# First version of the masked target-attention kernel in raw Bass: five hand-synchronised engine programs, software-pipelined over 32 key/value tiles in 4 blocks

A Trainium2 kernel in raw Bass, reviewed for correctness before it was run.

## The reference

~~~python
import numpy as np
import jax
import jax.numpy as jnp
def _softmax(x, axis=-1):
    return jax.nn.softmax(x, axis=axis)
def _gelu(x):
    return jax.nn.gelu(x, approximate=True)
def _silu(x):
    return jax.nn.silu(x)
def _sigmoid(x):
    return jax.nn.sigmoid(x)
def _layernorm(x, axis=-1, eps=1e-05):
    m = jnp.mean(x, axis=axis, keepdims=True)
    v = jnp.var(x, axis=axis, keepdims=True)
    return (x - m) / jnp.sqrt(v + eps)
def _scatter_add(tgt, idx, src, axis=0):
    return tgt.at[idx].add(src)
def _segment_sum(src, seg, n):
    return jax.ops.segment_sum(src, seg, n)
kernel_name = 'mk_rec_standalone_d1_rec_r8_fbc810'
def setup_inputs(seed: int=0):
    np.random.seed(seed)
    _w = jnp.asarray
    def _rec_inputs():
        import jax
        import jax.numpy as jnp
        _rk = jax.random.key(seed)
        r_target_key = -0.00154741 + 1.00114 * jax.random.normal(jax.random.fold_in(_rk, 1), (512, 64), jnp.float32)
        r_item_keys = -0.00010897 + 0.999902 * jax.random.normal(jax.random.fold_in(_rk, 2), (512, 200, 64), jnp.float32)
        r_item_values = 0.000157846 + 1.00013 * jax.random.normal(jax.random.fold_in(_rk, 3), (512, 200, 64), jnp.float32)
        r_mask = jax.random.randint(jax.random.fold_in(_rk, 4), (512, 200), 0, 2, jnp.int32)
        return (r_target_key, r_item_keys, r_item_values, r_mask)
    r_target_key, r_item_keys, r_item_values, r_mask = _rec_inputs()
    def _L0_rec_setup():
        import jax, jax.numpy as jnp
        import numpy as np
        B, L, D = (512, 200, 64)
        key = jax.random.key(seed)
        ks = jax.random.split(key, 7)
        target_key = jax.random.normal(ks[0], (B, D), dtype=jnp.float32)
        item_keys = jax.random.normal(ks[1], (B, L, D), dtype=jnp.float32)
        item_values = jax.random.normal(ks[2], (B, L, D), dtype=jnp.float32)
        mask = jax.random.randint(ks[3], (B, L), 0, 2, dtype=jnp.int32)
        scale = 1.0 / np.sqrt(D)
        W_target = jax.random.uniform(ks[4], (D, D), jnp.float32, -scale, scale)
        W_item = jax.random.uniform(ks[5], (D, D), jnp.float32, -scale, scale)
        W_value = jax.random.uniform(ks[6], (D, D), jnp.float32, -scale, scale)
        return {'target_key': target_key, 'item_keys': item_keys, 'item_values': item_values, 'mask': mask, 'W_target': W_target, 'W_item': W_item, 'W_value': W_value}
    _L0_rec_all = _L0_rec_setup()
    _L0_rec_in = {k: v for k, v in _L0_rec_all.items() if k in ('W_target', 'W_item', 'W_value')}
    del _L0_rec_all
    return {'r_target_key': r_target_key, 'r_item_keys': r_item_keys, 'r_item_values': r_item_values, 'r_mask': r_mask, 'L0_rec_W_target': _L0_rec_in['W_target'], 'L0_rec_W_item': _L0_rec_in['W_item'], 'L0_rec_W_value': _L0_rec_in['W_value']}
def reference(r_target_key, r_item_keys, r_item_values, r_mask, L0_rec_W_target, L0_rec_W_item, L0_rec_W_value):
    import jax
    import jax.numpy as jnp
    def _L0_rec_ref(target_key, item_keys, item_values, mask, W_target, W_item, W_value):
        import jax, jax.numpy as jnp
        import numpy as np
        B, L, D = (512, 200, 64)
        scaler = jnp.float32(D) ** 0.5
        q = target_key @ W_target.T
        k = jnp.einsum('bld,ed->ble', item_keys, W_item)
        v = jnp.einsum('bld,ed->ble', item_values, W_value)
        scores = jnp.einsum('bd,bld->bl', q, k) / scaler
        scores = scores + -100000000.0 * (1.0 - mask.astype(scores.dtype))
        w = jax.nn.softmax(scores, axis=1)
        return jnp.einsum('bl,bld->bd', w, v)
    y = _L0_rec_ref(r_target_key, r_item_keys, r_item_values, r_mask, L0_rec_W_target, L0_rec_W_item, L0_rec_W_value)
    return y
_drawn_inputs = setup_inputs
def setup_inputs(seed=0):
    import zlib
    import numpy as np
    out = dict(_drawn_inputs(seed))
    spreads = {}
    factors = {}
    for name, (base, spread) in spreads.items():
        noise = np.random.default_rng([zlib.crc32(name.encode()), seed]).standard_normal(out[name].shape)
        drawn = base * np.exp(spread * noise) if base else spread * noise
        out[name] = jnp.asarray(drawn.astype(out[name].dtype))
    for name, factor in factors.items():
        out[name] = (out[name] * factor).astype(out[name].dtype)
    return out
~~~

## The kernel

A first version; none has passed the check yet.

The kernel folds W_item into the query and W_value into the final projection, so that keys and values are each streamed once. Each 128-row tile holds 16 users times 8 chunks. Keys are transposed in item pairs and scored against a block-diagonal query, and the softmax maximum and sum are combined across a user's chunks by small matmuls. TensorE delays the second half of each tile's scoring by one step and the value weighting by one block, so that PSUM evacuation, exponentials and weight spreading overlap with its work. On TensorE and VectorE the steps of the first two blocks are unrolled and the rest run in a register loop (ScalarE and GpSimd unroll only the first block), with counting semaphores in place of a scheduler.

~~~python
from contextlib import ExitStack
import concourse.bass as bass
from concourse import mybir
ALU = mybir.AluOpType
ACT = mybir.ActivationFunctionType
F32 = mybir.dt.float32
AX_X = mybir.AxisListType.X
P = 128
CH = 8
TB = P // CH
BT = 8
GT = 4
GB = BT // GT
KILL = -1.0e38
MASKED = 1.0e8
def masked_attention_kernel(nc, target, keys, values, mask, w_target, w_item, w_value, out):
    B, L, D = keys.shape
    JL = L // CH
    NP = (JL + 1) // 2
    NS = 2 * NP
    NT = B // TB
    NBLK = NT // BT
    NPA = (NP + 1) // 2
    NPB = NP - NPA
    UB = BT * TB
    assert 2 * D == P and JL * CH == L and JL % 2 == 1 and NT % BT == 0 and UB == P and B <= 512
    pair_item = [min(2 * k, JL - 2) for k in range(NP)]
    keys_tiled = keys.rearrange("(t b) (c j) d -> t (b c) (j d)", b=TB, c=CH)
    values_tiled = values.rearrange("(t b) (c j) d -> t (b c) (j d)", b=TB, c=CH)
    mask_tiled = mask.rearrange("(t b) (c j) -> (b c) t j", b=TB, c=CH)
    out_blocks = out.rearrange("(n u) d -> n u d", u=UB)
    with ExitStack() as ctx:
        def sb(name, shape, dt=F32):
            return ctx.enter_context(nc.sbuf_tensor(name, shape, dt))
        def psum(name, shape):
            return ctx.enter_context(nc.psum_tensor(name, shape, F32))
        def sem(name):
            return ctx.enter_context(nc.semaphore(name))
        key_ring = sb("key_ring", [P, BT, JL * D])
        value_ring = sb("value_ring", [P, BT, JL * D])
        ident = sb("ident", [P, P])
        own_user = sb("own_user", [P, TB])
        ones = sb("ones", [P, 1])
        target_sb = sb("target_sb", [P, B // P, D])
        w_target_sb = sb("w_target_sb", [D, D])
        w_item_twice = sb("w_item_twice", [D, 2, D])
        w_value_twice = sb("w_value_twice", [D, 2, D])
        target_t = sb("target_t", [D, B])
        w_target_t = sb("w_target_t", [D, D])
        w_value_t = sb("w_value_t", [P, D])
        query_t = sb("query_t", [D, B])
        query_diag = sb("query_diag", [P, NT, 2, TB])
        mask_sb = sb("mask_sb", [P, NT, JL], mask.dtype)
        mask_bias = sb("mask_bias", [P, NT, NS])
        keys_t_a = sb("keys_t_a", [P, NPA * P])
        keys_t_b = sb("keys_t_b", [P, NPB * P])
        picked = sb("picked", [P, NS, TB])
        scores = sb("scores", [P, BT, NS])
        chunk_max = sb("chunk_max", [P, BT])
        user_max = sb("user_max", [GT, TB])
        user_max_rep = sb("user_max_rep", [GT, TB, CH])
        expd = sb("expd", [P, BT, NS])
        exp_sum = sb("exp_sum", [P, BT])
        weights_diag = sb("weights_diag", [P, BT, NS, TB])
        exp_sum_diag = sb("exp_sum_diag", [P, BT, TB])
        context_t = sb("context_t", [P, BT, TB])
        inv_sum = sb("inv_sum", [P, 1])
        result = sb("result", [P, D])
        ps_keys_a = psum("ps_keys_a", [P, 1024])
        ps_keys_b = psum("ps_keys_b", [P, 1024])
        ps_scores = psum("ps_scores", [P, 2, 512])
        ps_context = psum("ps_context", [P, 512])
        ps_misc = psum("ps_misc", [P, 512])
        ps_max_t = ps_misc[0:GT, 0:P]
        ps_max_back = ps_misc[:, P:P + GT]
        ps_sum = ps_misc[:, P + GT:P + GT + 1]
        ps_project = ps_misc[:, 192:192 + D]
        ps_w_target_t = ps_misc[0:D, 256:256 + D]
        ps_w_value_t = ps_misc[:, 320:320 + D]
        ps_target_t = ps_scores[0:D, 0, 0:B]
        ps_query_t = ps_scores[0:D, 1, 0:B]
        ps_query2 = ps_context[:, 0:B]
        context_cols = ps_context[:, 0:BT * 2 * TB].rearrange("p (s j b) -> p s j b", s=BT, j=2)
        s_targets = sem("s_targets")
        s_weights = sem("s_weights")
        s_mask = sem("s_mask")
        s_key = [sem(f"s_key{s}") for s in range(BT)]
        s_value = [sem(f"s_value{s}") for s in range(BT)]
        s_fill = sem("s_fill")
        s_ident = sem("s_ident")
        s_own = sem("s_own")
        s_zeroed = sem("s_zeroed")
        s_small_t = sem("s_small_t")
        s_small_t_copied = sem("s_small_t_copied")
        s_query = sem("s_query")
        s_query_copied = sem("s_query_copied")
        s_query2 = sem("s_query2")
        s_query_diag = sem("s_query_diag")
        s_mask_bias = sem("s_mask_bias")
        s_keys_a = sem("s_keys_a")
        s_keys_b = sem("s_keys_b")
        s_copied_a = sem("s_copied_a")
        s_copied_b = sem("s_copied_b")
        s_scored_a = sem("s_scored_a")
        s_scored_b = sem("s_scored_b")
        s_picked = sem("s_picked")
        s_scores = sem("s_scores")
        s_biased = sem("s_biased")
        s_chunk_max = sem("s_chunk_max")
        s_max_t = sem("s_max_t")
        s_user_max = sem("s_user_max")
        s_user_max_rep = sem("s_user_max_rep")
        s_max_back = sem("s_max_back")
        s_shifted = sem("s_shifted")
        s_exp = sem("s_exp")
        s_exp_sum = sem("s_exp_sum")
        s_spread = sem("s_spread")
        s_weighted = sem("s_weighted")
        s_sum_diag = sem("s_sum_diag")
        s_sum = sem("s_sum")
        s_inv_sum = sem("s_inv_sum")
        s_context = sem("s_context")
        s_project = sem("s_project")
        s_result = sem("s_result")
        s_stored = sem("s_stored")
        block = ctx.enter_context(nc.Block())
        @block.sync
        def _(sp):
            def load_key(i, s, first):
                if not first:
                    sp.wait_ge(s_keys_b, BT * (i - 1) + s + 1)
                sp.dma_start(key_ring[:, s, :], keys_tiled[i * BT + s]).then_inc(s_key[s], 16)
            def load_value(i, s, first):
                if not first:
                    sp.wait_ge(s_weighted, BT * (i - 1) + s + 1)
                sp.dma_start(value_ring[:, s, :], values_tiled[i * BT + s]).then_inc(s_value[s], 16)
            for s in range(BT):
                load_key(0, s, True)
            for s in range(BT):
                load_key(1, s, False)
                load_value(0, s, True)
            with sp.Fori(2, NBLK) as i:
                for s in range(BT):
                    load_key(i, s, False)
                    load_value(i - 1, s, False)
            for s in range(BT):
                load_value(NBLK - 1, s, False)
        @block.gpsimd
        def _(pool):
            nc.gpsimd.memset(ident[:], 0.0).then_inc(s_fill, 1)
            pool.wait_ge(s_fill, 1)
            nc.gpsimd.affine_select(out=ident[:], in_=ident[:], compare_op=ALU.not_equal, fill=1.0, base=0,
                                    pattern=[[-1, P]], channel_multiplier=1).then_inc(s_ident, 1)
            nc.gpsimd.memset(own_user[:], 1.0).then_inc(s_fill, 1)
            pool.wait_ge(s_fill, 2)
            nc.gpsimd.affine_select(out=own_user[:], in_=own_user[:], compare_op=ALU.is_ge, fill=0.0, base=0,
                                    pattern=[[-CH, TB]], channel_multiplier=1).then_inc(s_fill, 1)
            pool.wait_ge(s_fill, 3)
            nc.gpsimd.affine_select(out=own_user[:], in_=own_user[:], compare_op=ALU.is_ge, fill=0.0, base=CH - 1,
                                    pattern=[[CH, TB]], channel_multiplier=-1).then_inc(s_own, 1)
            pool.wait_ge(s_own, 1)
            def spread(i, s, first):
                if s % GT == 0:
                    pool.wait_ge(s_exp, GB * i + s // GT + 1)
                if not first:
                    pool.wait_ge(s_weighted, BT * (i - 1) + s + 1)
                nc.gpsimd.tensor_tensor(
                    weights_diag[:, s], expd[:, s, :].unsqueeze(2).to_broadcast([P, NS, TB]),
                    own_user[:].unsqueeze(1).to_broadcast([P, NS, TB]), ALU.mult).then_inc(s_spread, 1)
            for s in range(BT):
                spread(0, s, True)
            with pool.Fori(1, NBLK) as i:
                for s in range(BT):
                    spread(i, s, False)
        @block.scalar
        def _(act):
            act.dma_start(target_sb[:], target.rearrange("(n p) d -> p n d", p=P)).then_inc(s_targets, 16)
            act.dma_start(w_target_sb[:], w_target).then_inc(s_weights, 16)
            for j in range(2):
                act.dma_start(w_item_twice[:, j], w_item).then_inc(s_weights, 16)
                act.dma_start(w_value_twice[:, j], w_value).then_inc(s_weights, 16)
            act.dma_start(mask_sb[:], mask_tiled).then_inc(s_mask, 16)
            act.wait_ge(s_small_t, 1)
            nc.scalar.copy(target_t[:], ps_target_t).then_inc(s_small_t_copied, 1)
            act.wait_ge(s_query, 1)
            nc.scalar.mul(query_t[:], ps_query_t, float(D) ** -0.5).then_inc(s_query_copied, 1)
            def exponentials(g):
                act.wait_ge(s_shifted, g + 1)
            def step(i, s, first):
                t = BT * i + s
                act.wait_ge(s_keys_a, t + 1)
                if not (first and s == 0):
                    act.wait_ge(s_scored_a, t)
                nc.scalar.copy(keys_t_a[:], ps_keys_a[:, 0:NPA * P]).then_inc(s_copied_a, 1)
                if s == 2 and not first:
                    exp_group(GB * i - 1, GB - 1)
                if s == 2 + GT:
                    exp_group(GB * i, 0)
                act.wait_ge(s_keys_b, t + 1)
                if not (first and s == 0):
                    act.wait_ge(s_scored_b, t)
                nc.scalar.copy(keys_t_b[:], ps_keys_b[:, 0:NPB * P]).then_inc(s_copied_b, 1)
            def exp_group(g, half):
                act.wait_ge(s_shifted, g + 1)
                if half is not None:
                    pass
                rows = slice(half * GT, half * GT + GT)
                nc.scalar.activation(expd[:, rows, :], scores[:, rows, :], ACT.Exp).then_inc(s_exp, 1)
            def store(i):
                act.wait_ge(s_result, i + 1)
                act.dma_start(out_blocks[i], result[:]).then_inc(s_stored, 16)
            for s in range(BT):
                step(0, s, True)
            with act.Fori(1, NBLK) as i:
                for s in range(BT):
                    step(i, s, False)
                store(i - 1)
            exp_group(GB * NBLK - 1, GB - 1)
            store(NBLK - 1)
            act.wait_ge(s_stored, 16 * NBLK)
        @block.vector
        def _(dve):
            nc.vector.memset(ones[:], 1.0).then_inc(s_zeroed, 1)
            nc.vector.memset(query_diag[:], 0.0).then_inc(s_zeroed, 1)
            nc.vector.memset(mask_bias[:], KILL).then_inc(s_zeroed, 1)
            dve.wait_ge(s_small_t, 2)
            nc.vector.tensor_copy(w_target_t[:], ps_w_target_t).then_inc(s_small_t_copied, 1)
            nc.vector.tensor_copy(w_value_t[:], ps_w_value_t).then_inc(s_small_t_copied, 1)
            dve.wait_ge(s_query2, 1)
            dve.wait_ge(s_zeroed, 3)
            for j in range(2):
                half = slice(j * D, j * D + D)
                nc.vector.tensor_copy(query_diag[half, :, j, :],
                                      ps_query2[half, :].rearrange("p (t b) -> p t b", b=TB)).then_inc(s_query_diag, 1)
            dve.wait_ge(s_mask, 16)
            nc.vector.tensor_scalar(mask_bias[:, :, 0:JL - 1], mask_sb[:, :, 0:JL - 1], -1.0, MASKED,
                                    ALU.add, ALU.mult).then_inc(s_mask_bias, 1)
            nc.vector.tensor_scalar(mask_bias[:, :, NS - 1:NS], mask_sb[:, :, JL - 1:JL], -1.0, MASKED,
                                    ALU.add, ALU.mult).then_inc(s_mask_bias, 1)
            dve.wait_ge(s_own, 1)
            dve.wait_ge(s_mask_bias, 2)
            def pick_scores(i, s, first):
                t = BT * i + s
                dve.wait_ge(s_scored_b, t + 1)
                if not (first and s == 0):
                    dve.wait_ge(s_scores, t)
                products = ps_scores[:, s % 2, 0:NS * TB].rearrange("p (n b) -> p n b", b=TB)
                nc.vector.tensor_tensor(picked[:], products, own_user[:].unsqueeze(1).to_broadcast([P, NS, TB]),
                                        ALU.mult).then_inc(s_picked, 1)
                dve.wait_ge(s_picked, t + 1)
                nc.vector.tensor_reduce(scores[:, s, :], picked[:], AX_X, ALU.add).then_inc(s_scores, 1)
            def bias_and_chunk_max(i, h):
                g = GB * i + h
                rows = slice(h * GT, h * GT + GT)
                dve.wait_ge(s_scores, GT * (g + 1))
                nc.vector.tensor_tensor(scores[:, rows, :], scores[:, rows, :],
                                        mask_bias[:, bass.ds(g * GT, GT), :], ALU.add).then_inc(s_biased, 1)
                dve.wait_ge(s_biased, g + 1)
                nc.vector.tensor_reduce(chunk_max[:, rows], scores[:, rows, :], AX_X, ALU.max).then_inc(s_chunk_max, 1)
            def user_maxima(g):
                dve.wait_ge(s_max_t, g + 1)
                nc.vector.tensor_reduce(user_max[:], ps_max_t.rearrange("t (b c) -> t b c", c=CH), AX_X,
                                        ALU.max).then_inc(s_user_max, 1)
                dve.wait_ge(s_user_max, g + 1)
                nc.vector.tensor_copy(user_max_rep[:], user_max[:].unsqueeze(2).to_broadcast([GT, TB, CH])) \
                    .then_inc(s_user_max_rep, 1)
            def shift(g, h):
                rows = slice(h * GT, h * GT + GT)
                dve.wait_ge(s_max_back, g + 1)
                nc.vector.tensor_tensor(scores[:, rows, :], scores[:, rows, :],
                                        ps_max_back.unsqueeze(2).to_broadcast([P, GT, NS]),
                                        ALU.subtract).then_inc(s_shifted, 1)
            def sum_exponentials(g, h):
                rows = slice(h * GT, h * GT + GT)
                dve.wait_ge(s_exp, g + 1)
                nc.vector.tensor_reduce(exp_sum[:, rows], expd[:, rows, :], AX_X, ALU.add).then_inc(s_exp_sum, 1)
                dve.wait_ge(s_exp_sum, g + 1)
                nc.vector.tensor_tensor(exp_sum_diag[:, rows, :], exp_sum[:, rows].unsqueeze(2).to_broadcast([P, GT, TB]),
                                        own_user[:].unsqueeze(1).to_broadcast([P, GT, TB]),
                                        ALU.mult).then_inc(s_sum_diag, 1)
            def finish(i, first):
                dve.wait_ge(s_sum, i + 1)
                if not first:
                    dve.wait_ge(s_result, i)
                nc.vector.reciprocal(inv_sum[:], ps_sum).then_inc(s_inv_sum, 1)
                dve.wait_ge(s_weighted, BT * (i + 1))
                for j in range(2):
                    half = slice(j * D, j * D + D)
                    nc.vector.tensor_copy(context_t[half, :, :], context_cols[half, :, j, :]).then_inc(s_context, 1)
                dve.wait_ge(s_inv_sum, i + 1)
                dve.wait_ge(s_project, i + 1)
                if not first:
                    dve.wait_ge(s_stored, 16 * i)
                nc.vector.tensor_scalar(result[:], ps_project, inv_sum[:, 0:1], None, ALU.mult).then_inc(s_result, 1)
            def step(i, s, first):
                if s == 0 and not first:
                    user_maxima(GB * i - 1)
                if s == GT:
                    user_maxima(GB * i)
                pick_scores(i, s, first)
                if s == 1 and not first:
                    shift(GB * i - 1, GB - 1)
                if s == 1 + GT:
                    shift(GB * i, 0)
                if s == 3 and not first:
                    sum_exponentials(GB * i - 1, GB - 1)
                if s == 3 + GT:
                    sum_exponentials(GB * i, 0)
                if s % GT == GT - 1:
                    bias_and_chunk_max(i, s // GT)
            for s in range(BT):
                step(0, s, True)
            for s in range(BT):
                step(1, s, False)
            finish(0, True)
            with dve.Fori(2, NBLK) as i:
                for s in range(BT):
                    step(i, s, False)
                finish(i - 1, False)
            user_maxima(GB * NBLK - 1)
            shift(GB * NBLK - 1, GB - 1)
            sum_exponentials(GB * NBLK - 1, GB - 1)
            finish(NBLK - 1, False)
        @block.tensor
        def _(pe):
            pe.wait_ge(s_ident, 1)
            pe.wait_ge(s_targets, 16)
            for n in range(B // P):
                last = nc.tensor.transpose(ps_target_t[:, n * P:(n + 1) * P], target_sb[:, n, :], ident[:])
            last.then_inc(s_small_t, 1)
            pe.wait_ge(s_weights, 16 * 5)
            nc.tensor.transpose(ps_w_target_t, w_target_sb[:], ident[0:D, 0:D])
            nc.tensor.transpose(ps_w_value_t, w_value_twice[:].rearrange("e j d -> e (j d)"),
                                ident[0:D, 0:D]).then_inc(s_small_t, 1)
            pe.wait_ge(s_small_t_copied, 3)
            nc.tensor.matmul(ps_query_t, w_target_t[:], target_t[:], start=True, stop=True).then_inc(s_query, 1)
            pe.wait_ge(s_query_copied, 1)
            nc.tensor.matmul(ps_query2, w_item_twice[:].rearrange("e j d -> e (j d)"), query_t[:],
                             start=True, stop=True).then_inc(s_query2, 1)
            def transpose_keys(i, s, first, part):
                t = BT * i + s
                if part == 0:
                    pe.wait_ge(s_key[s], 16 * (i + 1))
                pairs, dst, copied, done = ((range(NPA), ps_keys_a, s_copied_a, s_keys_a),
                                            (range(NPA, NP), ps_keys_b, s_copied_b, s_keys_b))[part]
                if not (first and s == 0):
                    pe.wait_ge(copied, t)
                for n, k in enumerate(pairs):
                    c = pair_item[k] * D
                    last = nc.tensor.transpose(dst[:, n * P:(n + 1) * P], key_ring[:, s, c:c + P], ident[:])
                last.then_inc(done, 1)
            def score(i, s, first, part):
                t = BT * i + s
                pairs, src, copied, done = ((range(NPA), keys_t_a, s_copied_a, s_scored_a),
                                            (range(NPA, NP), keys_t_b, s_copied_b, s_scored_b))[part]
                pe.wait_ge(copied, t + 1)
                if part == 0:
                    if first and s == 0:
                        pe.wait_ge(s_query_diag, 2)
                    if not (first and s < 2):
                        pe.wait_ge(s_picked, t - 1)
                query = query_diag[:, t].rearrange("p j b -> p (j b)") if isinstance(t, int) else \
                    query_diag[:, bass.ds(t, 1)].rearrange("p t j b -> p (t j b)")
                for n, k in enumerate(pairs):
                    last = nc.tensor.matmul(ps_scores[:, s % 2, k * 2 * TB:(k + 1) * 2 * TB],
                                            src[:, n * P:(n + 1) * P], query, start=True, stop=True)
                last.then_inc(done, 1)
            def weigh_values(i, s, first, part):
                if part == 0:
                    pe.wait_ge(s_value[s], 16 * (i + 1))
                    pe.wait_ge(s_spread, BT * i + s + 1)
                    if s == 0 and not first:
                        pe.wait_ge(s_context, 2 * i)
                for k in (range(NPA), range(NPA, NP))[part]:
                    c = pair_item[k] * D
                    last = nc.tensor.matmul(
                        ps_context[:, s * 2 * TB:(s + 1) * 2 * TB], value_ring[:, s, c:c + P],
                        weights_diag[:, s, 2 * k:2 * k + 2, :].rearrange("p n b -> p (n b)"),
                        start=(k == 0), stop=(k == NP - 1))
                if part == 1:
                    last.then_inc(s_weighted, 1)
            def turn_maxima(g, h):
                pe.wait_ge(s_chunk_max, g + 1)
                nc.tensor.matmul(ps_max_t, chunk_max[:, h * GT:(h + 1) * GT], ident[:],
                                 start=True, stop=True).then_inc(s_max_t, 1)
            def turn_back(g):
                pe.wait_ge(s_user_max_rep, g + 1)
                nc.tensor.matmul(ps_max_back, user_max_rep[:].rearrange("t b c -> t (b c)"), ident[0:GT, 0:GT],
                                 start=True, stop=True).then_inc(s_max_back, 1)
            def finish(i):
                pe.wait_ge(s_sum_diag, GB * (i + 1))
                nc.tensor.matmul(ps_sum, exp_sum_diag[:].rearrange("p s b -> p (s b)"), ones[:],
                                 start=True, stop=True).then_inc(s_sum, 1)
                pe.wait_ge(s_context, 2 * (i + 1))
                nc.tensor.matmul(ps_project, context_t[:].rearrange("p s b -> p (s b)"), w_value_t[:],
                                 start=True, stop=True).then_inc(s_project, 1)
            def step(i, s, first):
                transpose_keys(i, s, first, 0)
                if s > 0:
                    score(i, s - 1, first, 1)
                elif not first:
                    score(i - 1, BT - 1, False, 1)
                if s == 1 and not first:
                    turn_back(GB * i - 1)
                if s == 1 + GT:
                    turn_back(GB * i)
                if not first:
                    weigh_values(i - 1, s, i is 1, 0)
                transpose_keys(i, s, first, 1)
                score(i, s, first, 0)
                if not first:
                    weigh_values(i - 1, s, i is 1, 1)
                if s == 0 and not first:
                    turn_maxima(GB * i - 1, GB - 1)
                if s == GT:
                    turn_maxima(GB * i, 0)
            for s in range(BT):
                step(0, s, True)
            for s in range(BT):
                step(1, s, False)
            finish(0)
            with pe.Fori(2, NBLK) as i:
                for s in range(BT):
                    step(i, s, False)
                finish(i - 1)
            score(NBLK - 1, BT - 1, False, 1)
            for s in range(BT):
                weigh_values(NBLK - 1, s, False, 0)
                weigh_values(NBLK - 1, s, False, 1)
                if s == 0:
                    turn_maxima(GB * NBLK - 1, GB - 1)
                if s == 1:
                    turn_back(GB * NBLK - 1)
            finish(NBLK - 1)
_INS = ["r_target_key", "r_item_keys", "r_item_values", "r_mask", "L0_rec_W_target", "L0_rec_W_item", "L0_rec_W_value"]
def kernel(**inputs):
    import numpy as np
    import concourse.bacc as bacc
    from concourse.bass_utils import run_bass_kernel_spmd
    nc = bacc.Bacc("TRN2", target_bir_lowering=False, num_devices=1)
    arrays, args = {}, []
    for name in _INS:
        a = np.ascontiguousarray(inputs[name])
        arrays[f"{name}_dram"] = a
        args.append(nc.dram_tensor(f"{name}_dram", a.shape, mybir.dt.from_np(a.dtype), kind="ExternalInput").ap())
    shape = inputs["r_target_key"].shape
    out = nc.dram_tensor("out_dram", shape, F32, kind="ExternalOutput").ap()
    masked_attention_kernel(nc, *args, out)
    r = run_bass_kernel_spmd(nc, [arrays], core_ids=[0])
    return r.results[0]["out_dram"]
~~~

## The check

The check is the build for the chip, then a run in the instruction-level simulator with its race detector on. The run must end, and the outputs must be finite and agree with the reference within bounds. The ways it can end:

A. it passes
B. a data race: two accesses to the same memory (SBUF, PSUM or DRAM) that nothing orders, a PSUM bank conflict among them
C. a semaphore race: a wait that different increments can meet, or an increment or clear that is not ordered with a wait and can change what the wait sees
D. deadlock or hang: instructions wait on each other for ever, whether the build finds the cycle, the simulator stops, or the run times out
E. NaN or inf turns up in an output or on the way
F. wrong values: finite, but they differ from the reference by more than the check allows
G. a read of memory that was never written or still holds another tile's data, or an access out of bounds
H. the build refuses the kernel: no space, an operand or instruction that the hardware rules do not allow, or a check of the builder such as low-precision accumulation
I. the chip stops the program with an error

## The review, before the run

The sizes are B=512, JL=25, NP=13 (7+6), NS=26, NT=32, BT=8, NBLK=4, GB=2.

**Space.** The two rings take 51,200 B per partition each, and everything else brings the total to about 145 KB. PSUM is 2+2+2+1+1 = 8 banks, exactly full. No matmul output crosses a bank.

**Block boundary on TensorE against VectorE (least trusted).** In `step`, PE emits part 1 of tile t's score one step late: `if s > 0: score(i, s - 1, first, 1)`, `elif not first: score(i - 1, BT - 1, False, 1)`. Only part 1 increments `s_scored_b`.
- After `step(1, 7)`, PE has scored part 1 of tiles 0..14, so `s_scored_b` = 15. Tile 15's part 1 sits in `step(2, 0)`, inside `pe.Fori(2, NBLK)`.
- Before that loop PE runs `finish(0)`, which executes `pe.wait_ge(s_context, 2 * (i + 1))`, a wait for 2.
- `s_context` is incremented only in DVE's `finish`. DVE reaches `finish(0)` only after `step(1, 7)`, whose `pick_scores(1, 7)` has t = 15 and runs `dve.wait_ge(s_scored_b, t + 1)`, a wait for 16.

PE therefore waits for DVE's context copies, while DVE waits for a score that PE emits only after that wait. No other engine increments either semaphore. ACT then stops in `store(0)` on `s_result`, and the sync and Pool queues stop behind them. The Trainium skill's "Debugging Trainium Hangs" lists such an unsatisfiable set of semaphore waits as a kernel-level hang cause. The boundary between blocks 0 and 1 escapes because no `finish` lies there.

**A second fault behind it.** `exp_sum_diag` has one copy. DVE's `sum_exponentials(2, 0)` at `step(1, 7)` rewrites rows 0..3, and nothing makes it wait for PE's `ps_sum` matmul of block 0. DVE stops in `pick_scores(1, 7)` before reaching that write, so this run never makes the access.

**Checked and found safe up to that point.**
- `ps_keys_a/b` and `keys_t_a/b`: PE waits `copied >= t` and ACT waits `s_scored >= t`.
- `ps_scores`: the banks alternate, and part 0 waits `s_picked >= t - 1`, so tile t-2 has been read.
- `scores`: DVE waits on `s_exp` in `sum_exponentials` before the next block's picks reach those rows.
- `expd`: ACT's overwrite follows `s_shifted`, which follows `turn_back`, which follows the `weigh_values` that waited on `s_spread`.
- `ps_misc` bank: `turn_maxima(g)` follows `s_chunk_max`, which DVE produces after waiting on `s_exp` for g-1, so the earlier `shift` has been read. The `ps_sum` write of `finish(0)` follows `s_copied_b >= 15`, and ACT makes that copy after `exp_group(2, 0)` saw `s_shifted >= 3`.
- `ps_context`: a start clears written-bits over the whole bank ("PSUM — Partial Sum Buffer" in the Trainium skill). The 13 matmuls of one slot are not interleaved with another group in that bank, so accumulation holds.
- Key and value rings: one semaphore per slot, and each reload waits for the last reader.
- `s_weights` and `s_small_t_copied` are waited on only at their full totals, 80 and 3.
- Same-engine reads after writes on DVE and Pool are each guarded by a wait.

**Layout and numerics.** The last pair is items 23 and 24. Duplicate slot 24 keeps `KILL`, and slot 25 takes mask column 24. The query scale is 1/8, and exp sees -1e8 or -1e38 only as zero. User order s*16+b matches `out_blocks`. `i is 1` is true for the static block and false for the loop value.

**Build.** Register-valued waits and slices look plausible, but the pages do not fully settle them. No operand breaks a stated rule: at most one PSUM input per DVE instruction, and no Pool or DMA access to PSUM.

Chances: A 2%, B 5%, C 2%, D 83%, E 1%, F 1%, G 1%, H 4%, I 1%.

Forecast: D.

## The result

The version deadlocked.

~~~text
DeadlockException: Deadlock detected!
simulate(): machine quiescent with 9 timeline(s) still parked — deadlock:
  core 0 I-1441: parked on DeviceAcquire { device: Engine { engine: PE, component: WAIT_STAGE }, role: OTHER, parts: DeviceParts { mask: 65535, mode: 0 } }
  core 0 I-1441: parked on SemWait { wait: SyncWait { sync_type: semaphore, id: 152, ant_name: Some("s_context"), wait_mode: sem_ge_imm, wait_value: Some(2), wait_reg: None }, receive_overhead_ns: 29 }
  core 0 I-1443: parked on DeviceAcquire { device: Engine { engine: PE, component: WAIT_STAGE }, role: OTHER, parts: DeviceParts { mask: 65535, mode: 0 } }
  core 0 I-2097: parked on SemWait { wait: SyncWait { sync_type: semaphore, id: 131, ant_name: Some("s_keys_b"), wait_mode: sem_ge_reg, wait_value: None, wait_reg: Some("SP_tmp_93") }, receive_overhead_ns: 0 }
  core 0 I-2117: parked on SemWait { wait: SyncWait { sync_type: semaphore, id: 154, ant_name: Some("s_result"), wait_mode: sem_ge_reg, wait_value: None, wait_reg: Some("Activation_Activation___fori_394_i_snap_397") }, receive_overhead_ns: 4 }
  core 0 I-316: parked on SemWait { wait: SyncWait { sync_type: semaphore, id: 145, ant_name: Some("s_exp"), wait_mode: sem_ge_reg, wait_value: None, wait_reg: Some("Pool_tmp_312") }, receive_overhead_ns: 8 }
  core 0 I-618: parked on SemWait { wait: SyncWait { sync_type: semaphore, id: 135, ant_name: Some("s_scored_b"), wait_mode: sem_ge_imm, wait_value: Some(16), wait_reg: None }, receive_overhead_ns: 11 }
  Core 0: DVE waits for PE, PE waits for DVE.
  The program has branches, so an instruction said to be still to come may never run.
  Core 0: DVE is stuck at I-618 (EventSemaphore, just before kernel.py:248): s_scored_b (Sem135) is 15 and must be >= 16. PE I-1482 (Matmult, kernel.py:365) would add 1, but comes 19 instructions after I-1441, where PE is stuck; 8 more instructions would add to it.
  Core 0: PE is stuck at I-1441 (Matmult, kernel.py:395): s_context (Sem152) is 0 and must be >= 2. DVE I-633 (TensorCopy, kernel.py:289) would add 1, but comes 8 instructions after I-618, where DVE is stuck; 5 more instructions would add to it.
  Core 0: ACT is stuck at I-2117 (FusedRegOps, just before kernel.py:211): s_result (Sem154) is 0 and must be >= 1. DVE I-637 (TensorScalarPtr, kernel.py:294) would add 1, but comes 11 instructions after I-618, where DVE is stuck; 2 more instructions would add to it.
[cut]
~~~

## The repair

A later version passed the same check. Against the failing version:

~~~diff
--- before.py
+++ after.py
@@ -184,8 +184,6 @@
             nc.scalar.copy(target_t[:], ps_target_t).then_inc(s_small_t_copied, 1)
             act.wait_ge(s_query, 1)
             nc.scalar.mul(query_t[:], ps_query_t, float(D) ** -0.5).then_inc(s_query_copied, 1)
-            def exponentials(g):
-                act.wait_ge(s_shifted, g + 1)
             def step(i, s, first):
                 t = BT * i + s
                 act.wait_ge(s_keys_a, t + 1)
@@ -202,8 +200,6 @@
                 nc.scalar.copy(keys_t_b[:], ps_keys_b[:, 0:NPB * P]).then_inc(s_copied_b, 1)
             def exp_group(g, half):
                 act.wait_ge(s_shifted, g + 1)
-                if half is not None:
-                    pass
                 rows = slice(half * GT, half * GT + GT)
                 nc.scalar.activation(expd[:, rows, :], scores[:, rows, :], ACT.Exp).then_inc(s_exp, 1)
             def store(i):
@@ -270,56 +266,65 @@
                 nc.vector.tensor_tensor(scores[:, rows, :], scores[:, rows, :],
                                         ps_max_back.unsqueeze(2).to_broadcast([P, GT, NS]),
                                         ALU.subtract).then_inc(s_shifted, 1)
-            def sum_exponentials(g, h):
+            def sum_exponentials(g, h, after_sum):
                 rows = slice(h * GT, h * GT + GT)
                 dve.wait_ge(s_exp, g + 1)
                 nc.vector.tensor_reduce(exp_sum[:, rows], expd[:, rows, :], AX_X, ALU.add).then_inc(s_exp_sum, 1)
                 dve.wait_ge(s_exp_sum, g + 1)
+                if after_sum is not None:
+                    dve.wait_ge(s_sum, after_sum)
                 nc.vector.tensor_tensor(exp_sum_diag[:, rows, :], exp_sum[:, rows].unsqueeze(2).to_broadcast([P, GT, TB]),
                                         own_user[:].unsqueeze(1).to_broadcast([P, GT, TB]),
                                         ALU.mult).then_inc(s_sum_diag, 1)
-            def finish(i, first):
+            def invert_sums(i, first):
                 dve.wait_ge(s_sum, i + 1)
                 if not first:
                     dve.wait_ge(s_result, i)
                 nc.vector.reciprocal(inv_sum[:], ps_sum).then_inc(s_inv_sum, 1)
+            def copy_context(i):
                 dve.wait_ge(s_weighted, BT * (i + 1))
                 for j in range(2):
                     half = slice(j * D, j * D + D)
                     nc.vector.tensor_copy(context_t[half, :, :], context_cols[half, :, j, :]).then_inc(s_context, 1)
+            def finish(i, first):
                 dve.wait_ge(s_inv_sum, i + 1)
                 dve.wait_ge(s_project, i + 1)
                 if not first:
                     dve.wait_ge(s_stored, 16 * i)
                 nc.vector.tensor_scalar(result[:], ps_project, inv_sum[:, 0:1], None, ALU.mult).then_inc(s_result, 1)
-            def step(i, s, first):
+            def step(i, s, first, peeled):
                 if s == 0 and not first:
                     user_maxima(GB * i - 1)
                 if s == GT:
                     user_maxima(GB * i)
+                if s == BT - 1 and not first:
+                    invert_sums(i - 1, peeled)
+                    copy_context(i - 1)
                 pick_scores(i, s, first)
                 if s == 1 and not first:
                     shift(GB * i - 1, GB - 1)
                 if s == 1 + GT:
                     shift(GB * i, 0)
                 if s == 3 and not first:
-                    sum_exponentials(GB * i - 1, GB - 1)
+                    sum_exponentials(GB * i - 1, GB - 1, None)
                 if s == 3 + GT:
-                    sum_exponentials(GB * i, 0)
+                    sum_exponentials(GB * i, 0, None if first else i)
                 if s % GT == GT - 1:
                     bias_and_chunk_max(i, s // GT)
             for s in range(BT):
-                step(0, s, True)
-            for s in range(BT):
-                step(1, s, False)
+                step(0, s, True, True)
+            for s in range(BT):
+                step(1, s, False, True)
             finish(0, True)
             with dve.Fori(2, NBLK) as i:
                 for s in range(BT):
-                    step(i, s, False)
+                    step(i, s, False, False)
                 finish(i - 1, False)
             user_maxima(GB * NBLK - 1)
             shift(GB * NBLK - 1, GB - 1)
-            sum_exponentials(GB * NBLK - 1, GB - 1)
+            sum_exponentials(GB * NBLK - 1, GB - 1, None)
+            invert_sums(NBLK - 1, False)
+            copy_context(NBLK - 1)
             finish(NBLK - 1, False)
         @block.tensor
         def _(pe):
@@ -379,59 +384,66 @@
                         start=(k == 0), stop=(k == NP - 1))
                 if part == 1:
                     last.then_inc(s_weighted, 1)
-            def turn_maxima(g, h):
+            def turn_maxima(g, h, results):
                 pe.wait_ge(s_chunk_max, g + 1)
+                if results is not None:
+                    pe.wait_ge(s_result, results)
                 nc.tensor.matmul(ps_max_t, chunk_max[:, h * GT:(h + 1) * GT], ident[:],
                                  start=True, stop=True).then_inc(s_max_t, 1)
             def turn_back(g):
                 pe.wait_ge(s_user_max_rep, g + 1)
                 nc.tensor.matmul(ps_max_back, user_max_rep[:].rearrange("t b c -> t (b c)"), ident[0:GT, 0:GT],
                                  start=True, stop=True).then_inc(s_max_back, 1)
-            def finish(i):
+            def sum_by_user(i, shifted):
                 pe.wait_ge(s_sum_diag, GB * (i + 1))
+                pe.wait_ge(s_shifted, shifted)
                 nc.tensor.matmul(ps_sum, exp_sum_diag[:].rearrange("p s b -> p (s b)"), ones[:],
                                  start=True, stop=True).then_inc(s_sum, 1)
+            def project(i):
                 pe.wait_ge(s_context, 2 * (i + 1))
+                pe.wait_ge(s_inv_sum, i + 1)
                 nc.tensor.matmul(ps_project, context_t[:].rearrange("p s b -> p (s b)"), w_value_t[:],
                                  start=True, stop=True).then_inc(s_project, 1)
-            def step(i, s, first):
+            def step(i, s, first, peeled):
                 transpose_keys(i, s, first, 0)
                 if s > 0:
                     score(i, s - 1, first, 1)
-                elif not first:
-                    score(i - 1, BT - 1, False, 1)
                 if s == 1 and not first:
                     turn_back(GB * i - 1)
                 if s == 1 + GT:
                     turn_back(GB * i)
                 if not first:
-                    weigh_values(i - 1, s, i is 1, 0)
+                    weigh_values(i - 1, s, peeled, 0)
                 transpose_keys(i, s, first, 1)
                 score(i, s, first, 0)
                 if not first:
-                    weigh_values(i - 1, s, i is 1, 1)
+                    weigh_values(i - 1, s, peeled, 1)
+                if s == 6 and not first:
+                    sum_by_user(i - 1, GB * i + 1)
+                if s == BT - 1:
+                    score(i, s, first, 1)
                 if s == 0 and not first:
-                    turn_maxima(GB * i - 1, GB - 1)
+                    turn_maxima(GB * i - 1, GB - 1, None if peeled else i - 1)
                 if s == GT:
-                    turn_maxima(GB * i, 0)
-            for s in range(BT):
-                step(0, s, True)
-            for s in range(BT):
-                step(1, s, False)
-            finish(0)
+                    turn_maxima(GB * i, 0, None)
+            for s in range(BT):
+                step(0, s, True, True)
+            for s in range(BT):
+                step(1, s, False, True)
+            project(0)
             with pe.Fori(2, NBLK) as i:
                 for s in range(BT):
-                    step(i, s, False)
-                finish(i - 1)
-            score(NBLK - 1, BT - 1, False, 1)
+                    step(i, s, False, False)
+                project(i - 1)
             for s in range(BT):
                 weigh_values(NBLK - 1, s, False, 0)
                 weigh_values(NBLK - 1, s, False, 1)
                 if s == 0:
-                    turn_maxima(GB * NBLK - 1, GB - 1)
+                    turn_maxima(GB * NBLK - 1, GB - 1, NBLK - 1)
                 if s == 1:
                     turn_back(GB * NBLK - 1)
-            finish(NBLK - 1)
+            sum_by_user(NBLK - 1, GB * NBLK)
+            project(NBLK - 1)
 _INS = ["r_target_key", "r_item_keys", "r_item_values", "r_mask", "L0_rec_W_target", "L0_rec_W_item", "L0_rec_W_value"]
 def kernel(**inputs):
     import numpy as np
~~~

## Why

**The lines.** On PE, the second half of a tile's score is issued one step late, and only that half increments `s_scored_b`. `step` has `if s > 0: score(i, s - 1, first, 1)` and `elif not first: score(i - 1, BT - 1, False, 1)`. The second half of block 1's last tile, t = 15, is therefore scored in `step(2, 0)`, inside `pe.Fori(2, NBLK)`. Before that loop stands `finish(0)`, with `pe.wait_ge(s_context, 2 * (i + 1))`, a wait for 2.

**Code order on PE.** First come the steps of blocks 0 and 1. Then `finish(0)` issues the sum matmul and the project matmul that carries the `s_context` wait (I-1441). After that comes the loop, with tile 15's second half (I-1482, 19 instructions later).

**Code order on DVE.** `pick_scores(1, 7)` runs `dve.wait_ge(s_scored_b, t + 1)`, a wait for 16 (before kernel.py:248). The context copies in `finish(0)` come later (I-633, 8 instructions after I-618).

**The count.** Block 0 gives 7 increments of `s_scored_b` (tiles 0 to 6). `step(1, 0)` gives tile 7, and the rest of block 1 gives tiles 8 to 14. The total is 15, as printed. DVE waits for an increment that PE holds behind I-1441. PE waits there for an increment that DVE holds behind I-618. ACT's wait on `s_result` in `store(0)` is a consequence. Counting forward, SP stops at `load_key(3, 0)`, which needs `s_keys_b` at 17, and Pool at `spread(1, 4)`, which needs `s_exp` at 4. The part of the tool's list that is shown agrees on those two semaphores and does not print their values.

**The repair.** Two changes each cut the cycle:
- On PE, `score(i, s, first, 1)` moves to the end of the step at `s == BT - 1`, ahead of `project(i - 1)`. The carry across the block boundary and the extra call after the loop go.
- On DVE, `invert_sums(i - 1, peeled)` and `copy_context(i - 1)` move ahead of `pick_scores` at `s == BT - 1`. They need the earlier weighting, the sum and, inside the loop, DVE's own earlier `s_result`.

By the code, either alone would break this cycle; neither was run alone. Each puts an increment ahead of the wait that held it back, so this is a cure.

Moving only the score would expose a second fault. DVE's `sum_exponentials(2, 0)` at `step(1, 7)` rewrites rows 0 to 3 of `exp_sum_diag`, and with only the score moved nothing orders that write against PE's block-0 sum matmul (not run). The repair issues `sum_by_user` at `s == 6` and makes DVE wait on `s_sum`. `invert_sums` already waits for the same value earlier in that DVE step, so `after_sum` only repeats it.

**The other waits concern the shared bank of `ps_misc`, not the deadlock.**
- The `s_shifted` wait keeps the earlier sum matmul off a bank that `shift` still reads.
- The `s_inv_sum` wait states that the reciprocal has read `ps_sum` before the project matmul writes that bank.
- The `s_result` wait in `turn_maxima` repeats, inside the loop, an order that runs through ACT: `store` waits on `s_result` before the copy that the next `score` needs. In the tail no such path exists. There, the failing version leaves DVE's read of `ps_project` for block 2 unordered against `turn_maxima` for the last half block (not run).

Removing `exponentials` and the `pass` branch, and replacing `i is 1` by `peeled`, change no behaviour here.

**Not settled.** Only the whole repair was run, so which of the added waits the check would have demanded is not shown.

## On a chip

The fault would hang a chip too: each engine runs its own in-order program, and neither wait can be met whatever the timing. This rests on the code and on the Trainium skill's "Debugging Trainium Hangs", which lists unsatisfiable semaphore waits as a cause of kernel hangs; no chip run is shown.

## The review in hindsight

The review named the cause and the letter. The deciding step was to count which tiles' second halves PE has issued when it reaches `finish(0)`: "After `step(1, 7)`, PE has scored part 1 of tiles 0..14, so `s_scored_b` = 15." It set that against DVE's wait for 16 and placed both increments in code order. The tool printed exactly 15 and 16, and 0 and 2. The review also foresaw that ACT, SP and Pool would stop behind.

Its second fault, in `exp_sum_diag`, is not independent of the first: in the failing code the increment of `s_scored_b` to 16 lies behind the block-0 sum matmul on PE, so the wait in `pick_scores(1, 7)` would itself hold that write back. The fault becomes real once the score alone is moved ahead of `finish(0)`, and the repair orders that write.

One hazard further on is not in the review. It clears the `ps_misc` bank only "up to that point", and its argument covers the reads by `shift` and the first sum write. In the tail, DVE's read of `ps_project` in `finish(2)` has no order against PE's `turn_maxima` in the same bank. Following `s_result` past the loop would have shown it: apart from DVE's own wait in `finish`, only ACT waits on it, and PE's tail up to that matmul depends on nothing ACT does after its wait in `store(2)`. This does not touch the forecast.

## What to carry to other kernels

When one engine's program delays part of a stage by a step, list what is still pending at every place where other work is put between two steps: a prologue's end, a loop's edge, a per-block epilogue. For each wait there, count the semaphore at that point and find the next increment in the producer's code order; if that increment lies behind a wait that needs one of the pending pieces, and the first engine issues that piece only after its own wait, the two hang. After such a cycle is broken, check the single-copy buffers and shared PSUM banks behind it, because code that never ran has not been checked.
